# A change to a kernel

A Trainium2 kernel in raw Bass. Each change is traced through the code before it is run; then its result is given, and at the end why.

## The inputs

From the reference program:

~~~python
kernel_name = 'mk_conv_preact_d1_conv_nchw256_r2_0708f7'
_drawn_inputs = setup_inputs
def setup_inputs(seed: int=0):
    np.random.seed(seed)
    _w = jnp.asarray
    def _rec_inputs():
        import jax
        import jax.numpy as jnp
        _gk = jax.random.key(seed)
        x = 7.22e-05 + 1 * jax.random.normal(jax.random.fold_in(_gk, 1), (32, 128, 32, 32), jnp.float32)
        return x
    x = _rec_inputs()
    def _L0_conv_setup():
        import jax, jax.numpy as jnp
        import numpy as np
        EPS = 1e-05
        def _bn(x, gamma, beta, axes, ch_shape):
            mean = jnp.mean(x, axis=axes, keepdims=True)
            var = jnp.var(x, axis=axes, keepdims=True)
            xn = (x - mean) * jax.lax.rsqrt(var + EPS)
            return xn * gamma.reshape(ch_shape) + beta.reshape(ch_shape)
        key = jax.random.key(seed)
        ks = jax.random.split(key, 5)
        b, d, n1, n2 = (32, 128, 32, 32)
        k_dim, h, v = (16, 4, 32)
        n = n1 * n2
        m = n
        std_kv = 1.0 / np.sqrt(d)
        std_q = 1.0 / np.sqrt(d * k_dim)
        return {'x': jax.random.normal(ks[0], (b, d, n1, n2), jnp.float32), 'Wq': jax.random.normal(ks[1], (k_dim * h, d), jnp.float32) * std_q, 'Wk': jax.random.normal(ks[2], (k_dim, d), jnp.float32) * std_kv, 'Wv': jax.random.normal(ks[3], (v, d), jnp.float32) * std_kv, 'E': jax.random.normal(ks[4], (n, m, k_dim), jnp.float32), 'gamma_v': jnp.ones((m,), jnp.float32), 'beta_v': jnp.zeros((m,), jnp.float32), 'gamma_q': jnp.ones((k_dim,), jnp.float32), 'beta_q': jnp.zeros((k_dim,), jnp.float32)}
    _L0_conv_all = _L0_conv_setup()
    _L0_conv_in = {k: v for k, v in _L0_conv_all.items() if k in ('Wq', 'Wk', 'Wv', 'E', 'gamma_v', 'beta_v', 'gamma_q', 'beta_q')}
    del _L0_conv_all
    return {'x': x, 'L0_conv_Wq': _L0_conv_in['Wq'], 'L0_conv_Wk': _L0_conv_in['Wk'], 'L0_conv_Wv': _L0_conv_in['Wv'], 'L0_conv_E': _L0_conv_in['E'], 'L0_conv_gamma_v': _L0_conv_in['gamma_v'], 'L0_conv_beta_v': _L0_conv_in['beta_v'], 'L0_conv_gamma_q': _L0_conv_in['gamma_q'], 'L0_conv_beta_q': _L0_conv_in['beta_q']}
def setup_inputs(seed=0):
    import zlib
    import numpy as np
    out = dict(_drawn_inputs(seed))
    spreads = {'L0_conv_gamma_v': (1.0, 0.2),
     'L0_conv_beta_v': (0.0, 0.1),
     'L0_conv_gamma_q': (1.0, 0.2),
     'L0_conv_beta_q': (0.0, 0.1)}
    factors = {'L0_conv_Wk': 8.0}
    for name, (base, spread) in spreads.items():
        noise = np.random.default_rng([zlib.crc32(name.encode()), seed]).standard_normal(out[name].shape)
        drawn = base * np.exp(spread * noise) if base else spread * noise
        out[name] = jnp.asarray(drawn.astype(out[name].dtype))
    for name, factor in factors.items():
        out[name] = (out[name] * factor).astype(out[name].dtype)
    return out
~~~

## The kernel

This version passes the check below. Parts that the changes do not touch are left out, as marked.

~~~python
import concourse.bass as bass
from concourse import mybir
from contextlib import ExitStack
def lambda_conv_kernel(nc: bass.Bass, x, Wq, Wk, Wv, E, gamma_v, beta_v, gamma_q, beta_q, out):
    f32 = mybir.dt.float32
    f32r = mybir.dt.float32r
    ALU = mybir.AluOpType
    ACT = mybir.ActivationFunctionType
    AX = mybir.AxisListType
    P = 128
    B, C, H, W = x.shape
    D = C
    J = H * W // D
    N = H * W
    KD = Wk.shape[0]
    NH = Wq.shape[0] // KD
    V = Wv.shape[0]
    A = P // V
    G = B // A
    BV = B * V
# ... lines 21 to 23 left out
    TN = P // KD
    TILES = N // TN
    PAIRS = TILES // 2
    HALF = P // 2
    BANK = 512
    MJ = J // 2
    BC = BV // 2
    NP = 7
# ... lines 32 to 42 left out
    QS = 3
# ... lines 44 to 47 left out
    def sb(name, shape, dt=f32, stack=ctx):
        return stack.enter_context(nc.sbuf_tensor(name, shape, dt))
    with ctx:
        same_k = sb("same_k", [P, P])
        row_mask = sb("row_mask", [P, TN])
        fold = sb("fold", [P, KD])
        ones = sb("ones", [P, 1])
# ... lines 55 to 66 left out
        q_stats = sb("q_stats", [P, KD, A, 6])
# ... lines 68 to 73 left out
        q_sum = sb("q_sum", [P, KD, 3])
        q_in = sb("q_in", [P, 2, TN, KD])
        q_sq = sb("q_sq", [P, KD])
        q_out = sb("q_out", [P, 2])
        q_tmp = sb("q_tmp", [P, 4])
        q_scale = sb("q_scale", [P, 1])
# ... lines 80 to 87 stand in the diff
        x_more = sb("x_more", [P, SLOTS - MAIN, J * D], stack=early)
        early.close()
        e_hi = sb("e_hi", [P, NP, MJ, TN, KD], f32r)
        e_lo = sb("e_lo", [P, NP, MJ, TN, KD], f32r)
        early = ExitStack()
        top_level = sb("top_level", [P, J // 2, G, KD], stack=early)
        level = sb("level", [P, J // 2, G, KD], stack=early)
        early.close()
        content = sb("content", [P, BV])
        early = ExitStack()
        bn6 = sb("bn6", [P, SLOTS, 2, 2, 3], stack=early)
        v_stats = sb("v_stats", [P, J, A + 1, 6], stack=early)
        early.close()
        q_blk = sb("q_blk", [P, 2 * QT, BH])
        early = ExitStack()
        ident = sb("ident", [P, P], stack=early)
        group_avg = sb("group_avg", [P, P], stack=early)
        w_rows = sb("w_rows", [PC, D], stack=early)
        w_cols = sb("w_cols", [D, PC], stack=early)
        early.close()
        head = sb("head", [P, BC])
        early = ExitStack()
        keys = sb("keys", [P, J, G, A, KD], stack=early)
        exp_sum = sb("exp_sum", [P, B * KD], stack=early)
        lam_diag = sb("lam_diag", [P, BV], stack=early)
        key_max = sb("key_max", [P, G, KD], stack=early)
        key_top = sb("key_top", [P, 1], stack=early)
# ... lines 115 to 120 stand in the diff
        v_nat = sb("v_nat", [P, J, BV], stack=early)
        inner = ExitStack()
        x_main = sb("x_main", [P, MAIN, J * D], stack=inner)
        x_t = sb("x_t", [D, 2, J * C], stack=inner)
        q_nat = sb("q_nat", [P, QS, J, KD, G, NH], stack=inner)
        inner.close()
        t_raw = sb("t_raw", [P, 3, MJ, BC], stack=early)
        early.close()
# ... lines 129 to 142 stand in the diff
        FIRST_SLOTS = ((0, 1, 2, 3), (4, 5, 6, 0), (1, 2, 3, 4))
        def raw_block(t, half, col):
            return t[:, half * MJ:(half + 1) * MJ, col * BC:(col + 1) * BC]
        def value_raw(i):
            return (raw_block(v_nat, 0, 0), t_raw[:, 1], t_raw[:, 0], raw_block(v_nat, 0, 1),
                    raw_block(v_nat, 1, 0), t_raw[:, 2], raw_block(v_nat, 1, 1))[i]
        def value_lo(i):
            return (raw_block(b_lo, 0, 0), t_lo[:, 1], t_lo[:, 0], raw_block(b_lo, 0, 1),
                    raw_block(b_lo, 1, 0), t_lo[:, 2], raw_block(b_lo, 1, 1))[i]
        def value_hi(i):
            return v_hi[:, V_HI_SLOT[i]]
        def e_block(tile, half):
            return e_nat[:, tile * TN:(tile + 1) * TN, half * MJ * KD:(half + 1) * MJ * KD
                         ].rearrange("p n (j k) -> p j n k", j=MJ)
# ... lines 157 to 173 left out
        def sem(name):
            return ctx.enter_context(nc.semaphore(name))
# ... lines 176 to 195 left out
        q_stats_done = sem("q_stats_done")
        q_stored = [sem(f"q_stored{i}") for i in range(QS)]
# ... lines 198 to 206 left out
        exp_summed = sem("exp_summed")
        v_var_ready = sem("v_var_ready")
        v_rstd_ready = sem("v_rstd_ready")
        v_affine = sem("v_affine")
        v_normed = sem("v_normed")
        v_normed_act = sem("v_normed_act")
        t_ready = sem("t_ready")
        v_hi_first = sem("v_hi_first")
        v_hi_ready = sem("v_hi_ready")
# ... lines 216 to 222 stand in the diff
        lam_zeroed = sem("lam_zeroed")
        lam_masked = sem("lam_masked")
        lam_spread = sem("lam_spread")
        content_ready = sem("content_ready")
        q_moments = sem("q_moments")
# ... lines 228 to 234 left out
        e_lo_ready = sem("e_lo_ready")
# ... lines 236 to 240 left out
        res_loaded = sem("res_loaded")
# ... lines 242 to 250 left out
        def _(sp):
            def load_x(b, i):
                sp.dma_start(x_in(i), x_v[:, bass.ds(b, 1), :]).then_inc(x_loaded[i], 16)
            def held(value):
                return value if isinstance(value, int) else sp.snap(value)
            def load_e(p, tile):
                n = held(p * (2 * TN) + tile * TN)
                sp.dma_start(e_nat[:, tile * TN:(tile + 1) * TN], e_v[:, bass.ds(n, TN), :]).then_inc(e_loaded[tile], 16)
            def next_e(p):
                sp.wait_ge(e_lo_ready, p * NP + NP - 1)
                load_e(p + 1, 1)
                sp.wait_ge(e_lo_ready, p * NP + NP)
                load_e(p + 1, 0)
# ... lines 264 to 266 left out
            def load_res(grp, half):
                at = held(grp * GN)
                for a in range(A):
                    sp.dma_start(res[a * V:(a + 1) * V, :, half, :],
                                 x_q[:, a * G * NH:(a + 1) * G * NH, bass.ds(at, GN)]).then_inc(res_loaded, 16)
            def store_res(grp, half, begin=0, end=GN, rows=range(G * NH)):
                at = held(grp * GN + begin)
                for a in range(A):
                    sp.dma_start(out_q[:, a * G * NH + rows.start:a * G * NH + rows.stop, bass.ds(at, end - begin)],
                                 res[a * V:(a + 1) * V, rows.start:rows.stop, half, begin:end]).then_inc(res_stored, 16)
            def store_q(a):
                sp.wait_ge(proj_read, 8 * a + 8)
                sp.dma_start(q_dram[:, a], q_nat[:, a % QS].rearrange("p j k g h -> p (j k) (g h)")
                             ).then_inc(q_stored[a % QS], 16)
            for i in range(GB // 2):
                load_x(i, i)
            sp.dma_start(w_rows[0:QC, :], Wq).then_inc(weights_loaded, 16)
            sp.dma_start(w_rows[QC:QC + KC, :], Wk).then_inc(weights_loaded, 16)
            sp.dma_start(w_rows[QC + KC:PC, :], Wv).then_inc(weights_loaded, 16)
            for i in range(GB // 2, SLOTS):
                load_x(i, i)
            sp.dma_start(gam_v[:, :], gamma_v.rearrange("(p j) -> p j", j=J)).then_inc(params_loaded, 16)
            sp.dma_start(bet_v[:, :], beta_v.rearrange("(p j) -> p j", j=J)).then_inc(params_loaded, 16)
            for n in range(TN):
                sp.dma_start(gam_q[n * KD:(n + 1) * KD, :], gamma_q.rearrange("(k a) -> k a", a=1)).then_inc(params_loaded, 16)
                sp.dma_start(bet_q[n * KD:(n + 1) * KD, :], beta_q.rearrange("(k a) -> k a", a=1)).then_inc(params_loaded, 16)
            for b in range(B - SLOTS):
                sp.wait_ge(x_transposed, b + 1)
                load_x(b + SLOTS, b % SLOTS)
                if b % G == 2 and b > G:
                    store_q(b // G - 1)
            load_e(0, 0)
            load_e(0, 1)
            store_q(A - 2)
            store_q(A - 1)
            next_e(0)
            for i in range(QS):
                sp.wait_ge(q_stored[i], 16 * len(range(i, A, QS)))
# ... lines 305 to 314 stand in the diff
            sp.wait_ge(res_added, 2)
            store_res(0, 0)
            def even_loads(p, grp, half):
                next_e(p)
                sp.wait_ge(res_added, p)
                store_res(grp - 1, 1 - half)
            def odd_loads(p, grp, half, queries=True):
                next_e(p)
                sp.wait_ge(res_stored, grp * (16 * A))
                load_res(grp + 1, 1 - half)
                if queries:
                    sp.wait_ge(q_diag_ready, p + 1)
                    load_q(grp + 2, half)
            odd_loads(3, 1, 1)
            sp.wait_ge(queried, PPB)
            with sp.Fori(1, BLOCKS - 1) as blk:
                for half in range(2):
                    even_loads(blk * PPB + 2 * half, blk * 2 + half, half)
                    odd_loads(blk * PPB + 2 * half + 1, blk * 2 + half, half)
# ... lines 334 to 336 left out
            sp.wait_ge(res_added, PAIRS - 1)
            store_res(GROUPS - 1, 1, 0, 2 * TN)
            sp.wait_ge(res_added, PAIRS)
            store_res(GROUPS - 1, 1, 2 * TN, GN, range(0, G * NH // 2))
            sp.wait_ge(res_added, PAIRS + 1)
            store_res(GROUPS - 1, 1, 2 * TN, GN, range(G * NH // 2, G * NH))
            sp.wait_ge(res_stored, (GROUPS + 2) * 16 * A)
        @block.gpsimd
        def _(pool):
            steps = [0]
            def link(ins):
                steps[0] += 1
                ins.then_inc(pool_step, 1)
                pool.wait_ge(pool_step, steps[0])
            pool.memset(ident[:], 0.0).then_inc(memsets, 1)
            pool.memset(group_avg[:], 1.0 / (4 * GN_C)).then_inc(memsets, 1)
            pool.memset(row_mask[:], 1.0).then_inc(memsets, 1)
            pool.memset(ones[:], 1.0).then_inc(consts, 1)
# ... lines 355 to 362 left out
            pool.affine_select(out=row_mask[:], in_=row_mask[:], compare_op=ALU.is_ge, fill=0.0, base=0,
                               pattern=[[-KD, TN]], channel_multiplier=1).then_inc(memsets, 1)
# ... lines 365 to 367 left out
            pool.affine_select(out=row_mask[:], in_=row_mask[:], compare_op=ALU.is_ge, fill=0.0, base=KD - 1,
                               pattern=[[KD, TN]], channel_multiplier=-1).then_inc(consts, 1)
            pool.memset(ones_sq[:], 1.0).then_inc(ones_ready, 1)
            pool.memset(lam_diag[:], 0.0).then_inc(lam_zeroed, 1)
            def norm_images(k):
# ... lines 373 to 378 left out
                ins = pool.tensor_tensor(gn_bias[:, sl], gn_out[:, sl, 1], gn_rstd[:, sl], ALU.mult)
# ... lines 380 to 383 left out
                for i in range(sl.start, sl.stop):
                    xi = x_in(i)
                    pool.tensor_scalar(xi, xi, gn_rstd[:, i:i + 1], gn_bias[:, i:i + 1],
                                       ALU.mult, ALU.add).then_inc(x_normed, 1)
            def shift_keys(a):
                pool.wait_ge(key_spread_ready, a + 1)
                pool.tensor_tensor(keys[:, :, :, a], keys[:, :, :, a], key_spread[:].unsqueeze(1).to_broadcast([P, J, G, KD]),
                                   ALU.subtract).then_inc(keys_shifted, 1)
            def sum_keys(a):
                pool.wait_ge(keys_exp, a + 1)
                if a > 0:
                    pool.wait_ge(exp_summed, a)
# ... lines 396 to 398 left out
                pool.tensor_tensor(of_a, level[:, 0], level[:, 1], ALU.add).then_inc(exp_summed, 1)
            def values_rstd(part):
                js = slice(V_PARTS[part].start, V_PARTS[part].stop)
                pool.wait_ge(v_var_ready, part + 1)
                pool.tensor_tensor(v_rstd[:, js], v_var[:, js], minus_half[:, js], ALU.pow).then_inc(v_rstd_ready, 1)
            def first_lo(n):
                pool.wait_ge(e_hi_ready, n + 1 if n < 3 else NP)
                pool.tensor_tensor(e_lo[:, FIRST_SLOTS[0][n]], first_block(n), e_hi[:, FIRST_SLOTS[0][n]].bitcast(f32),
                                   ALU.subtract).then_inc(e_lo_ready, 1 if n < 3 else 4)
# ... lines 408 to 410 left out
            def e_sums(p, first=False):
                pool.wait_ge(e_loaded[1], p * 16 + 16)
                if not first:
                    pool.wait_ge(e_lo_ready, p * NP - NP + 3)
# ... lines 415 to 417 left out
                pool.tensor_tensor(s_buf[:, 1], s_buf[:, 0], e_block(0, 0), ALU.subtract).then_inc(s_ready, 1)
                a21 = e_block(1, 0)
                pool.tensor_tensor(a21, e_block(0, 0), a21, ALU.subtract).then_inc(s_ready, 1)
            def e_last_sum(p):
                pool.wait_ge(e_lo_ready, p * NP + 5)
                pool.wait_ge(s_ready, p * 4 - 4 * PLAIN + 2)
                a12 = e_block(0, 1)
                pool.tensor_tensor(a12, a12, s_buf[:, 1], ALU.subtract).then_inc(s_ready, 1)
# ... lines 426 to 458 left out
        def _(act):
# ... lines 460 to 476 left out
            def exp_keys(a):
                act.wait_ge(keys_shifted, a + 1)
                nc.scalar.activation(keys[:, :, :, a], keys[:, :, :, a], ACT.Exp).then_inc(keys_exp, 1)
            def first_hi(p, n):
# ... lines 481 to 484 left out
                if (p, n) in ((2, 1), (2, 2)):
                    act.wait_ge(first_summed, 4)
# ... lines 487 to 490 left out
            def split_hi(p, i):
# ... lines 492 to 497 left out
                if isinstance(p, int) and p == PLAIN:
                    if i in (1, 2):
                        act.wait_ge(half_done, 3)
                    else:
                        act.wait_ge(first_summed, 12 if i in (3, 4) else 8)
# ... lines 503 to 505 left out
            def first_values_hi(c):
                nc.scalar.activation(v_hi[:, c, 0], v_nat[:, 0, c * BC:(c + 1) * BC], ACT.Identity, bias=v_shift[:, 0:1],
                                     scale=v_scale[:, 0:1]).then_inc(v_hi_first if c == 0 else v_hi_ready, 1)
            def values_hi(j):
                s = (0, 4)[j // MJ]
                nc.scalar.activation(v_hi[:, s:s + 2, j % MJ], v_nat[:, j].rearrange("p (c v) -> p c v", c=2), ACT.Identity,
                                     bias=v_shift[:, j:j + 1], scale=v_scale[:, j:j + 1]).then_inc(v_hi_ready, 1)
            def normalise(j):
                act.wait_ge(v_hi_ready, j + 1)
                nc.scalar.activation(v_nat[:, j], v_nat[:, j], ACT.Identity, bias=v_shift[:, j:j + 1],
                                     scale=v_scale[:, j:j + 1]).then_inc(v_normed_act, 1)
            def t_hi(i, n):
                act.wait_ge(t_ready, n)
                nc.scalar.activation(value_hi(i), value_raw(i), ACT.Copy).then_inc(t_hi_ready, 1)
# ... lines 520 to 526 left out
            for a in range(A):
                if a >= QS:
                    act.wait_ge(q_stored[a % QS], 16 * (a // QS))
                    act.wait_ge(q_stats_done, a - QS + 1)
                for i in range(G):
# ... lines 532 to 539 left out
                    elif a > 0:
                        read_proj(8 * a - 1, a - 1, G - 1, (a - 1) % QS)
# ... lines 542 to 547 left out
            read_proj(B - 1, A - 1, G - 1, (A - 1) % QS)
            exp_keys(2)
            act.wait_ge(v_affine, 1)
            first_values_hi(0)
            first_values_hi(1)
            values_hi(1)
# ... lines 554 to 569 stand in the diff
            nc.scalar.activation(content[:], ps_b[:, 1], ACT.Copy).then_inc(content_ready, 1)
            def norm_queries(p, i, part):
                if part.start == 0:
                    if i % 2 == 0:
                        act.wait_ge(q_blk_loaded[i // 2], (p // PPB) * 16 + 16)
                    if i % 2 == 0 and not (isinstance(p, int) and p == 0):
# ... lines 576 to 578 left out
                for n in part:
                    ins = nc.scalar.activation(to[:, n], of, ACT.Identity, bias=q_shift_n[:, n:n + 1], scale=q_scale_n[:, n:n + 1])
                if part.stop == TN:
# ... lines 582 to 594 left out
            act.wait_ge(q_stored[0], 32)
            act.wait_ge(q_stats_done, A)
            t_hi(1, 2)
            t_hi(2, 2)
            first_hi(2, 3)
            act.wait_ge(q_affine, 1)
            norm_queries(0, 0, ALL)
# ... lines 602 to 609 stand in the diff
            for i in range(PLAIN, PPB):
                pair(i, i, False)
            with act.Fori(1, BLOCKS - 1) as blk:
                for i in range(PPB):
                    pair(blk * PPB + i, i, False)
            for i in range(PPB):
                pair((BLOCKS - 1) * PPB + i, i, i == PPB - 1)
        @block.vector
        def _(dve):
            steps = [0]
            def link(ins):
                steps[0] += 1
                ins.then_inc(dve_step, 1)
                dve.wait_ge(dve_step, steps[0])
            dve.wait_ge(consts, 6)
            link(nc.vector.tensor_reduce(fold[:], ident[:].rearrange("p (m k) -> p k m", k=KD), AX.X, ALU.add))
            nc.vector.tensor_copy(same_k[:].rearrange("p (m k) -> p m k", k=KD),
                                  fold[:].unsqueeze(1).to_broadcast([P, TN, KD])).then_inc(same_k_ready, 1)
            def gn_moments(k, part=None, halves=range(2)):
                b, count = BATCHES[k]
                part = part or range(count)
# ... lines 631 to 642 left out
                nc.vector.tensor_scalar(sets[:, :, 2], sets[:, :, 2], 4.0 / (J * D), EPS, ALU.mult, ALU.add).then_inc(gn_stats, 1)
# ... lines 644 to 653 left out
            def some_query_stats(a, ks):
                dve.wait_ge(proj_read, 8 * a + 8)
                for k in ks:
                    ins = nc.vector.bn_stats(q_stats[:, k, a], q_nat[:, a % QS, :, k].rearrange("p j g h -> p j (g h)"))
                return ins
            def split_lo(p, i):
                dve.wait_ge(e_hi_ready, p * NP + i + 1)
                nc.vector.tensor_tensor(e_lo[:, i], e_source(i), e_hi[:, i].bitcast(f32),
                                        ALU.subtract).then_inc(e_lo_ready, 1)
            def first_lo(p, n):
                if (p, n) == (1, 0):
                    dve.wait_ge(e_lo_ready, NP)
                dve.wait_ge(e_hi_ready, p * NP + (n + 1 if n < 3 else NP))
                nc.vector.tensor_tensor(e_lo[:, FIRST_SLOTS[p][n]], first_block(n), e_hi[:, FIRST_SLOTS[p][n]].bitcast(f32),
                                        ALU.subtract).then_inc(e_lo_ready, 1 if n < 3 else 4)
            def value_split_lo(i):
                nc.vector.tensor_tensor(value_lo(i), value_raw(i), value_hi(i).bitcast(f32),
                                        ALU.subtract).then_inc(v_lo_ready, 1)
            def t_split_lo(i, n):
                dve.wait_ge(t_hi_ready, n)
                nc.vector.tensor_tensor(value_lo(i), value_raw(i), value_hi(i).bitcast(f32),
                                        ALU.subtract).then_inc(t_lo_ready, 1)
# ... lines 676 to 682 left out
            def keys_top(a):
# ... lines 684 to 687 left out
                nc.vector.tensor_scalar(key_diag[:], ident[:], key_top[:], None, ALU.mult).then_inc(key_diag_ready, 1)
# ... lines 689 to 729 left out
            some_query_stats(0, range(14, KD)).then_inc(q_stats_done, 1)
# ... lines 731 to 742 left out
            some_query_stats(1, range(10, KD)).then_inc(q_stats_done, 1)
# ... lines 744 to 748 left out
            def evacuate_head(p, odd):
                dve.wait_ge(product_done, p * NP - PLAIN * NP + 1)
                ins = nc.vector.tensor_tensor(head[:], BANK_OF[odd][0], content[:, 0:BC], ALU.add)
                if odd:
                    for t in range(2):
                        ins = nc.vector.tensor_tensor(pos[:, odd, t, BC:BV], bank_d, content[:, BC:BV], ALU.add)
# ... lines 755 to 782 left out
            def evacuate_first(p):
                for n, (bank, t, col) in enumerate(BANKS[n] for n in FINISH[p]):
                    cols = (left, right)[col]
                    dve.wait_ge(first_summed, p * 4 + n + 1)
                    if n == 0 and p > 1:
                        dve.wait_ge(queried, p - 1)
                    nc.vector.tensor_tensor(pos[:, p % 2, t, cols], bank, content[:, cols], ALU.add
                                            ).then_inc(evacuated, 4 if n == 0 else 1)
            def add_out(p):
                if p % 2 == 0:
                    dve.wait_ge(res_loaded, (p // 2 + 1) * (16 * A))
                dve.wait_ge(queried, p + 1)
                r = res[:, :, (p // 2) % 2, (p % 2) * 2 * TN:(p % 2 + 1) * 2 * TN].rearrange("v f (t n) -> v f t n", t=2)
                s = ps_b[:, 0, 0:BANK].rearrange("v (t f n) -> v f t n", t=2, n=TN)
                nc.vector.tensor_tensor(r, s, r, ALU.add).then_inc(res_added, 1)
            def add_group(p, half):
                dve.wait_ge(res_loaded, p * (8 * A) + 16 * A)
                dve.wait_ge(queried, p + 2)
                r = res[:, :, half].rearrange("v f (t n) -> v f t n", t=4)
                s = ps_b[:, 0].rearrange("v (t f n) -> v f t n", t=4, n=TN)
                nc.vector.tensor_tensor(r, s, r, ALU.add).then_inc(res_added, 2)
            def add_half(p, half):
                dve.wait_ge(queried, p + 1 + half)
                rows = slice(half * G * NH // 2, (half + 1) * G * NH // 2)
                r = res[:, :, (p // 2) % 2, (p % 2) * 2 * TN:(p % 2 + 1) * 2 * TN].rearrange("v f (t n) -> v f t n", t=2)
                s = ps_b[:, 0, half * BANK:(half + 1) * BANK].rearrange("v (t f n) -> v f t n", t=2, n=TN)
# ... lines 809 to 828 stand in the diff
                link(nc.vector.tensor_tensor(sets[:, :, :, 0], sets[:, :, :, 1], sets[:, :, :, 1], ALU.mult))
                link(nc.vector.tensor_reduce(q_sum[:], sets.rearrange("p k n s -> p k s n"), AX.X, ALU.add))
                link(nc.vector.scalar_tensor_tensor(q_sq[:], q_sum[:, :, 2], 1.0 / (G * J * NH // 2), q_sum[:, :, 0], ALU.mult, ALU.add))
                nc.vector.tensor_copy(q_in[:, 0], q_sum[:, :, 1].unsqueeze(1).to_broadcast([P, TN, KD]))
                nc.vector.tensor_copy(q_in[:, 1], q_sq[:].unsqueeze(1).to_broadcast([P, TN, KD])).then_inc(q_moments, 1)
            def query_affine():
                dve.wait_ge(q_averaged, 1)
                link(nc.vector.tensor_copy(q_out[:], q_ps))
                link(nc.vector.tensor_tensor(q_tmp[:, 2:3], q_out[:, 0:1], q_out[:, 0:1], ALU.mult))
                link(nc.vector.tensor_tensor(q_tmp[:, 0:1], q_out[:, 1:2], q_tmp[:, 2:3], ALU.subtract))
                nc.vector.tensor_scalar(q_tmp[:, 0:1], q_tmp[:, 0:1], EPS, None, ALU.add).then_inc(q_var_ready, 1)
                dve.wait_ge(q_rstd_ready, 1)
                link(nc.vector.tensor_tensor(q_scale[:], q_tmp[:, 1:2], gam_q[:], ALU.mult))
                link(nc.vector.tensor_tensor(q_tmp[:, 3:4], q_out[:, 0:1], q_scale[:], ALU.mult))
                link(nc.vector.tensor_tensor(q_shift[:], bet_q[:], q_tmp[:, 3:4], ALU.subtract))
                nc.vector.tensor_scalar(q_scale_n[:], row_mask[:], q_scale[:], None, ALU.mult)
                nc.vector.tensor_scalar(q_shift_n[:], row_mask[:], q_shift[:], None, ALU.mult).then_inc(q_affine, 1)
            value_stats(A - 1, A - 1, range(G - 2))
            def affine(part):
                js = slice(V_PARTS[part].start, V_PARTS[part].stop)
                dve.wait_ge(params_loaded, 16 * (2 + 2 * TN))
                dve.wait_ge(v_rstd_ready, part + 1)
                link(nc.vector.tensor_tensor(v_scale[:, js], v_rstd[:, js], gam_v[:, js], ALU.mult))
                link(nc.vector.tensor_tensor(v_tmp[:, js], v_mv[:, js, 0], v_scale[:, js], ALU.mult))
                nc.vector.tensor_tensor(v_shift[:, js], bet_v[:, js], v_tmp[:, js], ALU.subtract).then_inc(v_affine, 1)
            for part, js in enumerate(V_PARTS):
# ... lines 855 to 859 left out
                link(ins)
# ... lines 861 to 863 left out
            def normalise(j):
                dve.wait_ge(v_affine, 1)
                dve.wait_ge(v_hi_ready, j + 1)
                nc.vector.tensor_scalar(v_nat[:, j], v_nat[:, j], v_scale[:, j:j + 1], v_shift[:, j:j + 1],
                                        ALU.mult, ALU.add).then_inc(v_normed, 1)
            keys_max(A - 1)
            normalise(0)
            keys_top(A - 1)
            normalise(1)
            dve.wait_ge(key_top_spread, A)
            dve.wait_ge(keys_shifted, A - 1)
            nc.vector.tensor_tensor(keys[:, :, :, A - 1], keys[:, :, :, A - 1],
# ... lines 876 to 882 stand in the diff
            dve.wait_ge(q_stored[2], 16)
            dve.wait_ge(q_stats_done, A - 1)
# ... lines 885 to 914 stand in the diff
            evacuate_first(1)
            add_out(0)
            for n in range(3):
                split_lo(PLAIN, n)
            add_out(1)
            t_split_lo(3, 3)
            t_split_lo(5, 4)
            evacuate_first(2)
# ... lines 923 to 975 left out
        def _(pe):
# ... lines 977 to 1027 left out
            for a in range(A):
                for i in range(G):
# ... lines 1030 to 1039 left out
                        turn_key_max(TURNED_AT[b], b - 1)
                    if b in SPREAD_AT:
                        pe.wait_ge(key_spread_ready, SPREAD_AT[b] + 1)
                    if b not in (0, 2):
                        project(b - 1, (i - 1) % G)
                    if b in AVERAGE_AT:
# ... lines 1046 to 1070 stand in the diff
                pe.wait_ge(lam_masked, G)
                for s in range(B // TN):
                    cols = slice(s * TN * V, (s + 1) * TN * V)
                    ins = nc.tensor.matmul(ps_b[:, 1, cols], same_k[:], lam_diag[:, cols], start=True, stop=True)
                ins.then_inc(lam_spread, 1)
            def average_queries():
                pe.wait_ge(q_moments, 1)
                pe.wait_ge(lam_masked, G)
                pe.wait_ge(content_ready, 1)
                for s in range(2):
                    ins = nc.tensor.matmul(q_ps[:, s:s + 1], q_in[:, s].rearrange("p n k -> p (n k)"), inv_p[:],
# ... lines 1082 to 1084 left out
            def plain_sums(p, j, passes, last=False, only=None):
                half, slots_of = j // MJ, FIRST_SLOTS[p]
                order = FINISH[p] if j == J - 1 or p == 0 else FINISH[p - 1]
                for at, (bank, tile, col) in enumerate(BANKS[n] for n in order):
                    if only is not None and at not in only:
                        continue
# ... lines 1091 to 1096 stand in the diff
                    if p > 0 and j == 0:
                        pe.wait_ge(evacuated, p * NP - NP + (4, 5, 6, 7)[at])
                    for n, (e, v) in enumerate(((e_hi, hi), (e_lo, hi), (e_hi, lo))):
                        if n in passes:
                            ins = nc.tensor.matmul(bank, e[:, slot, j % MJ].rearrange("p n k -> p (n k)"), v,
                                                   start=(j == 0 and n == 0), stop=(j == J - 1 and n == 2),
                                                   skip_group_check=True)
                    if last:
                        ins.then_inc(first_summed, 1)
                return ins
            def product(p, odd, i, first=False, js=range(MJ)):
                pe.wait_ge(e_lo_ready, p * NP + i + 1)
# ... lines 1109 to 1111 left out
                hi, lo = value_hi(i), value_lo(i)
                for j in js:
                    for n, (e, v) in enumerate(((e_hi, hi), (e_lo, hi), (e_hi, lo))):
# ... lines 1115 to 1119 left out
            def query_images(odd, bank, groups=range(G)):
                for t in range(2):
                    for g in groups:
                        for a in range(A):
                            cols = slice((g * A + a) * V, (g * A + a + 1) * V)
                            to = bank * BANK + (t * G + g) * V
                            ins = nc.tensor.matmul(ps_b[a * V:(a + 1) * V, 0, to:to + V], pos[:, odd, t, cols],
                                                   q_diag[:, odd, t, (a * G + g) * V:(a * G + g + 1) * V], start=True, stop=True)
# ... lines 1128 to 1140 left out
                    product(p + 2, 0, 1)
                query_images(1, 1).then_inc(queried, 2)
            def query_half(p, half):
                pe.wait_ge(evacuated, p * NP + NP - 1 + half)
                pe.wait_ge(q_diag_ready, p + 1)
# ... lines 1146 to 1168 stand in the diff
                ins = plain_sums(0, j, (2,))
            ins.then_inc(half_done, 1)
            spread_content()
            for at in range(4):
                pe.wait_ge(v_lo_ready, (3, 3, 4, 4)[at])
                for j in range(MJ, J):
                    plain_sums(0, j, (2,), last=(j == J - 1), only=(at,))
            def plain_pair(p):
                pe.wait_ge(e_lo_ready, p * NP + 2)
                for j in range(MJ):
                    ins = plain_sums(p, j, (0, 1, 2))
                    if p == 1 and j == MJ - 2:
# ... lines 1181 to 1186 stand in the diff
                    plain_sums(p, j, (0, 1, 2))
                if p == 1:
                    query(0, first=True)
                plain_sums(p, J - 1, (0, 1, 2), last=True)
            plain_pair(1)
# ... lines 1192 to 1233 left out
~~~

## The check

Each version is built for the chip and then run in the instruction-level simulator with its race detector on. The run must end, and the outputs must be finite and agree with the reference within bounds. A version can fail by a data race, a semaphore race, a deadlock, NaN or inf, wrong values, a read of memory that it has not written, or a refusal by the build. The simulator fills memory that was never written with NaN and refuses most reads of bytes that still belong to an earlier tile.

## Change 1, to the kernel above

~~~diff
--- before.py
+++ after.py
@@ -80,8 +80,7 @@
         q_shift = sb("q_shift", [P, 1])
         q_scale_n = sb("q_scale_n", [P, TN])
         q_shift_n = sb("q_shift_n", [P, TN])
-        inv_sum = sb("inv_sum", [P, B // TN])
-        inv_mask = sb("inv_mask", [P, B // TN, A])
+        inv_sum = sb("inv_sum", [P, G])
         e_nat = sb("e_nat", [P, 2 * TN, J * KD])
         s_buf = sb("s_buf", [P, 2, MJ, TN, KD])
         early = ExitStack()
@@ -115,6 +114,9 @@
         key_diag = sb("key_diag", [P, P], stack=early)
         key_spread = sb("key_spread", [P, G, KD], stack=early)
         early.close()
+        early = ExitStack()
+        first_b21_lo = sb("first_b21_lo", [P, MJ, BC], f32r, stack=early)
+        early.close()
         res = sb("res", [P, G * NH, 2, GN])
         q_diag = sb("q_diag", [P, 2, 2, B * NH * TN])
         early = ExitStack()
@@ -129,14 +131,19 @@
         b_lo = sb("b_lo", [P, J, BV], f32r)
         t_lo = sb("t_lo", [P, 3, MJ, BC], f32r)
         v_hi = sb("v_hi", [P, NP, MJ, BC], f32r)
+        early = ExitStack()
+        skipped = sb("skipped", [P, 2, BV], stack=early)
+        first_b22_lo = sb("first_b22_lo", [P, MJ, BC], f32r, stack=early)
+        early.close()
         pos = sb("pos", [P, 2, 2, BV])
         ps_a = ctx.enter_context(nc.psum_tensor("ps_a", [P, 2, BV], f32))
         ps_b = ctx.enter_context(nc.psum_tensor("ps_b", [P, 2, BV], f32))
         q_dram = nc.dram_tensor("q_dram", (C, A, J * KD, G * NH), f32).ap()
         bank_a, bank_b, bank_c = ps_a[:, 0, 0:BANK], ps_a[:, 0, BANK:BV], ps_a[:, 1, 0:BANK]
         bank_d = ps_a[:, 1, BANK:BV]
-        sum_ps, q_ps = ps_b[:, 0, P:P + B // TN], ps_b[:, 0, 0:2]
+        sum_ps, q_ps = ps_b[:, 0, P:P + G], ps_b[:, 0, 0:2]
         gn_ps = ps_b[:, 1, 0:GB * 12]
+        lam_ps = ps_b[:, 0, BANK:BANK + G * V]
         turned_ps, spread_ps = ps_b[:, 0, 0:P], ps_b[:, 0, P:2 * P]
         V_HI_SLOT = [0, 2, 3, 1, 4, 6, 5]
         B12_HI_SLOT, B12_LO_SLOT = 1, 6
@@ -216,7 +223,7 @@
         v_lo_ready = sem("v_lo_ready")
         t_hi_ready = sem("t_hi_ready")
         t_lo_ready = sem("t_lo_ready")
-        lam_half = sem("lam_half")
+        lam_part = sem("lam_part")
         half_done = sem("half_done")
         first_summed = sem("first_summed")
         lam_summed = sem("lam_summed")
@@ -305,10 +312,10 @@
             sp.wait_ge(v_var_ready, 2)
             load_q(0, 0)
             load_q(1, 1)
-            sp.wait_ge(lam_summed, 1)
+            next_e(1)
+            sp.wait_ge(first_summed, 8)
             load_res(0, 0)
             load_res(1, 1)
-            next_e(1)
             next_e(2)
             sp.wait_ge(q_diag_ready, 2)
             load_q(2, 0)
@@ -554,16 +561,15 @@
             act.wait_ge(v_affine, 2)
             values_hi(2)
             values_hi(3)
+            act.wait_ge(q_stored[1], 16)
+            act.wait_ge(q_stats_done, 2)
+            values_hi(4)
             normalise(3)
             normalise(2)
             exp_keys(3)
-            act.wait_ge(q_stored[1], 16)
-            act.wait_ge(q_stats_done, 2)
-            values_hi(4)
             for j in range(5, J):
                 values_hi(j)
                 normalise(j - 1)
-            normalise(J - 1)
             for n in range(4):
                 first_hi(1, n)
             act.wait_ge(lam_spread, 1)
@@ -602,8 +608,8 @@
             norm_queries(1, 1, ALL)
             for n in range(3):
                 split_hi(PLAIN, n)
-            t_hi(3, 4)
-            t_hi(5, 3)
+            t_hi(3, 3)
+            t_hi(5, 4)
             norm_queries(2, 2, ALL)
             for n in range(3, NP - 1):
                 split_hi(PLAIN, n)
@@ -809,20 +815,17 @@
                 nc.vector.tensor_tensor(r[:, rows], s[:, rows], r[:, rows], ALU.add).then_inc(res_added, 1)
             def lam_scale():
                 dve.wait_ge(lam_summed, 1)
-                link(nc.vector.reciprocal(inv_sum[:], sum_ps))
-                masks = row_mask[:].rearrange("p (h a) -> p h a", a=A)
-                for half in range(2):
-                    rows = slice(half * HALF, (half + 1) * HALF)
-                    ins = nc.vector.tensor_tensor(inv_mask[rows], inv_sum[rows].unsqueeze(2).to_broadcast([HALF, B // TN, A]),
-                                                  masks[rows, half].unsqueeze(1).to_broadcast([HALF, B // TN, A]), ALU.mult)
+                for a in range(A):
+                    rows = slice(a * V, a * V + KD)
+                    ins = nc.vector.reciprocal(inv_sum[rows], sum_ps[rows])
                 link(ins)
                 dve.wait_ge(lam_zeroed, 1)
-                for half in range(2):
-                    rows = slice(half * HALF, (half + 1) * HALF)
-                    nc.vector.tensor_tensor(
-                        lam_diag[rows].rearrange("p (s h a v) -> p h s a v", h=2, a=A, v=V)[:, half],
-                        ps_b[rows].rearrange("p i (s f) -> p (i s) f", s=2)[:, :, 0:P].rearrange("p s (a v) -> p s a v", v=V),
-                        inv_mask[rows].unsqueeze(3).to_broadcast([HALF, B // TN, A, V]), ALU.mult).then_inc(lam_masked, G // 2)
+                for a in range(A):
+                    rows = slice(a * V, a * V + KD)
+                    nc.vector.tensor_tensor(lam_diag[rows].rearrange("p (g a v) -> p a g v", a=A, v=V)[:, a],
+                                            lam_ps[rows].rearrange("p (g v) -> p g v", v=V),
+                                            inv_sum[rows].unsqueeze(2).to_broadcast([KD, G, V]), ALU.mult
+                                            ).then_inc(lam_masked, G // A)
             def query_moments():
                 dve.wait_ge(q_stats_done, A)
                 sets = q_stats[:].rearrange("p k a (e s) -> p k (a e) s", s=3)
@@ -876,7 +879,6 @@
                                     spread_ps.rearrange("p (g k) -> p g k", k=KD).unsqueeze(1).to_broadcast([P, J, G, KD]),
                                     ALU.subtract).then_inc(keys_shifted, 1)
             some_query_stats(2, range(12, KD)).then_inc(q_stats_done, 1)
-            some_query_stats(A - 1, range(0, 4))
             dve.wait_ge(v_normed, 2)
             dve.wait_ge(v_normed_act, 2)
             nc.vector.tensor_tensor(t_raw[:, 0], raw_block(v_nat, 0, 1), raw_block(v_nat, 0, 0), ALU.subtract).then_inc(t_ready, 1)
@@ -885,30 +887,39 @@
             nc.vector.tensor_tensor(v_hi[:, B12_LO_SLOT], raw_block(v_nat, 0, 1), v_hi[:, B12_HI_SLOT].bitcast(f32),
                                     ALU.subtract).then_inc(v_lo_ready, 1)
             dve.wait_ge(t_ready, 1)
-            dve.wait_ge(lam_half, 1)
+            dve.wait_ge(lam_part, 2)
             nc.vector.tensor_tensor(raw_block(b_lo, 0, 0), raw_block(v_nat, 0, 0), v_hi[:, 0].bitcast(f32),
                                     ALU.subtract).then_inc(v_lo_ready, 1)
-            dve.wait_ge(v_normed_act, J - 2)
+            dve.wait_ge(v_affine, 2)
+            normalise(J - 1)
+            some_query_stats(A - 1, range(0, 6))
+            dve.wait_ge(v_normed, 3)
+            dve.wait_ge(v_normed_act, J - 3)
+            dve.wait_ge(lam_part, 4)
+            dve.wait_ge(exp_summed, A)
+            nc.vector.tensor_tensor(first_b21_lo[:], raw_block(v_nat, 1, 0), value_hi(4).bitcast(f32),
+                                    ALU.subtract).then_inc(v_lo_ready, 1)
+            lam_scale()
+            nc.vector.tensor_tensor(first_b22_lo[:], raw_block(v_nat, 1, 1), value_hi(6).bitcast(f32),
+                                    ALU.subtract).then_inc(v_lo_ready, 1)
+            for n in range(4):
+                first_lo(1, n)
             nc.vector.tensor_tensor(t_raw[:, 1], raw_block(v_nat, 1, 1), t_raw[:, 0], ALU.subtract).then_inc(t_ready, 1)
-            dve.wait_ge(t_ready, 2)
-            nc.vector.tensor_tensor(t_raw[:, 2], raw_block(v_nat, 1, 0), t_raw[:, 1], ALU.subtract).then_inc(t_ready, 1)
+            dve.wait_ge(content_ready, 1)
+            evacuate_first(0)
             dve.wait_ge(v_lo_ready, 1)
             b12 = raw_block(v_nat, 0, 1)
             nc.vector.tensor_tensor(b12, raw_block(v_nat, 1, 1), b12, ALU.subtract).then_inc(t_ready, 1)
-            dve.wait_ge(t_ready, 4)
-            dve.wait_ge(lam_half, 2)
-            value_split_lo(4)
-            lam_scale()
+            dve.wait_ge(t_ready, 3)
             value_split_lo(6)
-            for n in range(4):
-                first_lo(1, n)
-            dve.wait_ge(content_ready, 1)
-            evacuate_first(0)
-            some_query_stats(A - 1, range(4, KD)).then_inc(q_stats_done, 1)
+            some_query_stats(A - 1, range(6, KD)).then_inc(q_stats_done, 1)
             query_moments()
             for n in range(3):
                 first_lo(2, n)
+            nc.vector.tensor_tensor(t_raw[:, 2], raw_block(v_nat, 1, 0), t_raw[:, 1], ALU.subtract).then_inc(t_ready, 1)
+            dve.wait_ge(t_ready, 4)
             query_affine()
+            value_split_lo(4)
             t_split_lo(1, 1)
             t_split_lo(2, 2)
             first_lo(2, 3)
@@ -1046,25 +1057,27 @@
                         gn_average(AVERAGE_AT[b], b - 1)
             project(B - 1, G - 1)
             warm(30)
-            def lambda_half(half):
-                if half == 0:
+            def lambda_part(part):
+                if part == 0:
                     pe.wait_ge(keys_exp, A)
-                for j in range(half * MJ, half * MJ + MJ):
-                    if j < 2:
-                        pe.wait_ge(v_normed, j + 1)
-                    else:
-                        pe.wait_ge(v_normed_act, 2 if j < MJ else j - 1)
-                    for s in range(B // TN):
-                        for h in range(2):
-                            g = 2 * s + h
-                            ins = nc.tensor.matmul(ps_b[h * HALF:(h + 1) * HALF, s // 2, (s % 2) * BANK:(s % 2) * BANK + P],
-                                                   keys[:, j, g].rearrange("p a k -> p (a k)"), v_nat[:, j, g * P:(g + 1) * P],
-                                                   start=(j == 0), stop=(j == J - 1))
-                ins.then_inc(lam_half, 1)
+                    pe.wait_ge(v_normed, 2)
+                else:
+                    pe.wait_ge(v_normed_act, (0, 2, 4, 5)[part])
+                if part == A - 1:
+                    pe.wait_ge(v_normed, 3)
+                for j in (2 * part, 2 * part + 1):
+                    for g in range(G):
+                        for a in range(A):
+                            ins = nc.tensor.matmul(lam_ps[a * V:a * V + KD, g * V:(g + 1) * V], keys[:, j, g, a],
+                                                   v_nat[:, j, (g * A + a) * V:(g * A + a + 1) * V],
+                                                   start=(j == 0 and g == 0), stop=(j == J - 1), skip_group_check=True)
+                ins.then_inc(lam_part, 1)
             def sum_lambdas():
                 pe.wait_ge(exp_summed, A)
-                for s in range(B // TN):
-                    ins = nc.tensor.matmul(sum_ps[:, s:s + 1], exp_sum[:, s * P:(s + 1) * P], ones[:], start=True, stop=True)
+                for g in range(G):
+                    for a in range(A):
+                        ins = nc.tensor.matmul(sum_ps[a * V:a * V + KD, g:g + 1],
+                                               exp_sum[:, (g * A + a) * KD:(g * A + a + 1) * KD], ones[:], start=True, stop=True)
                 ins.then_inc(lam_summed, 1)
             def spread_content():
                 pe.wait_ge(same_k_ready, 1)
@@ -1091,6 +1104,8 @@
                     hi = v_hi[:, (0, 4)[half] + col, j % MJ]
                     if j < MJ and col == 1:
                         lo = v_hi[:, B12_LO_SLOT, j]
+                    elif j >= MJ and p < 2 - col:
+                        lo = (first_b21_lo, first_b22_lo)[col][:, j % MJ]
                     else:
                         lo = b_lo[:, j, col * BC:(col + 1) * BC]
                     slot = slots_of[2 * half + tile]
@@ -1146,23 +1161,20 @@
                 pe.wait_ge(res_added, p)
                 query_images(p % 2, half, range(half * G // 2, (half + 1) * G // 2)).then_inc(queried, 1)
             pe.wait_ge(e_lo_ready, 2)
-            for j in range(MJ):
+            for j in range(J):
                 if j == 0:
                     pe.wait_ge(v_hi_first, 1)
                     plain_sums(0, j, (0, 1), only=(0, 1))
+                if j == MJ:
+                    pe.wait_ge(e_lo_ready, NP)
                 pe.wait_ge(v_hi_ready, j + 1)
                 plain_sums(0, j, (0, 1), only=(2, 3) if j == 0 else None)
-                if j == 0:
+                if j == 1:
                     turn_key_max(A - 1, B)
-                if j == 1:
+                if j == 2:
                     spread_key_top(A - 1)
-            lambda_half(0)
-            pe.wait_ge(e_lo_ready, NP)
-            for j in range(MJ, J):
-                pe.wait_ge(v_hi_ready, j + 1)
-                plain_sums(0, j, (0, 1))
-                if j == MJ + 1:
-                    lambda_half(1)
+                if j >= MJ:
+                    lambda_part(j - MJ)
             sum_lambdas()
             pe.wait_ge(v_lo_ready, 2)
             for j in range(MJ):
@@ -1181,6 +1193,7 @@
                         average_queries()
                 ins.then_inc(half_done, 1)
                 pe.wait_ge(e_lo_ready, p * NP + NP)
+                pe.wait_ge(v_lo_ready, (0, 5, 6)[p])
                 if p == 2:
                     query(1)
                 for j in range(MJ, J - 1):
~~~

### Trace

1. Inventory, in diff order.
 - `inv_sum` becomes [P, G] and `inv_mask` goes.
 - `first_b21_lo` is placed over the start of `keys`. `skipped` and `first_b22_lo` are placed under `pos`.
 - `sum_ps` becomes 8 columns of ps_b bank 0. `lam_ps` is 256 columns of ps_b bank 1.
 - `lam_half` becomes `lam_part`.
 - SP: `next_e(1)` moves ahead of the res loads, which now wait on `first_summed` 8.
 - ACT: `values_hi(4)` moves earlier, `normalise(J - 1)` leaves, and the `t_hi(3/5)` counts swap.
 - DVE: `lam_scale` is rewritten; value splits, t sums and query stats are reordered.
 - PE: `lambda_part`, `sum_lambdas`, the `lo` choice in `plain_sums`, the first-pair loop, and a `v_lo_ready` wait in `plain_pair`.

2. Constants: J=8, KD=16, V=32, A=4, G=8, BV=1024, TN=8, MJ=4, BC=512, B//TN=4. Persistent space shrinks: 16+64 bytes become 32. The overlays are 8 KiB inside `keys`/`res` and 16 KiB inside `pos`, so neither raises the top.

3. Layout of the lambda blocks. `keys[:, j, g, a]` is [128,16] and `v_nat` columns are (g*4+a)*32. The output is partitions 32a..32a+15, columns 32g..32g+31. The old code took image 8*a+g from the same places. `exp_sum[:, (g*A+a)*KD ...]` matches the old order, in which 128 columns held 8 images. Output starts 0/32/64/96 are legal column tiles.

4. Do the `start` flags lose a partial sum? `start=(j == 0 and g == 0)` fires once per quadrant a, before any g>0 block there. The Trainium skill's PSUM page says such a matmul clears the bits of the whole bank on the quadrants it writes, and a later one without the flag overwrites where the bit is clear. So g=1..7 overwrite at j=0 and add at j=1..7. Between parts the PE runs only `plain_sums`, into ps_a. `turn_key_max` and `spread_key_top` run at j=1 and 2, before part 0 at j=4, and use bank 0. Nothing clears bank 1 midway.

5. `lam_scale`. The reciprocals cover rows 32a..32a+15, exactly those `sum_lambdas` wrote; rows 16..31 of each quadrant are neither written nor read. The multiply has shapes [16,8,32] on all sides and one PSUM input. Its destination row is 32a+k, and `same_k` sums rows of equal p mod 16, so k is kept. Off-block elements stay at the Pool memset zero, behind `lam_zeroed`. Four increments of G//A=2 give 8, the G that `spread_content` awaits. `link(ins)` on the fourth reciprocal covers the earlier ones on an in-order engine.

6. Normalisation counts. ACT gives `v_normed_act` 1 (j=3), 2 (j=2), 3 (j=4), 4 (j=5), 5 (j=6). DVE gives `v_normed` 1, 2 and then 3 for j=7. Part 0 waits `v_normed` 2; part 1 waits act 2; part 2 waits 4 (j=4,5); part 3 waits 5 and `v_normed` 3 (j=6,7). Every row is covered. DVE `normalise(7)` waits `v_affine` 2 and `v_hi_ready` 8, so ACT has finished reading raw row 7.

7. Could `values_hi(4)` hit live q_nat bytes earlier than before? The waits `q_stored[1], 16` and `q_stats_done, 2` moved with it and still precede it.

8. First stretch, looking for a cycle. PE j=1 needs `v_hi_ready` 2 and j=2 needs 3, both issued by ACT before it needs anything from the A-1 keys. Turn and spread then feed DVE `keys_top` and the subtract, then `exp_keys(3)`. PE j=4 needs `v_hi_ready` 5, now ahead of `exp_keys(3)`. `lambda_part(0)` waits `keys_exp` 4. DVE blocks on `lam_part` 2, which needs ACT `values_hi(5)` but no later DVE work. `lam_part` 4 needs `normalise(7)`, which DVE issues before waiting for it. Pool's order is left out; its printed waits do not name lambda semaphores.

9. `first_b21_lo` lies on `keys` bytes 0..8191. DVE writes it after `lam_part` 4 (PE reads done) and `exp_summed` 4 (Pool reads done). `exp_sum` and `lam_diag` begin 16 KiB and 18 KiB in, beyond it.

10. `first_b22_lo` lies on the second 8 KiB of `pos`, which is `pos[:, 1]`. What was there before? From `v_nat`'s start, `v_hi` spans 56–112 KiB. `q_nat` is 48 KiB, and the slot waits place slot 1 on v_hi slots 4 and 5, so slot 2 is 104–120 KiB, consistent with MAIN=8. MAIN's line is left out. `skipped` covers 112–120, leaving 120–128 without an earlier tenant under that placement. `evacuate_first(0)` writes `pos[:, 0]`. `evacuate_first(1)` writes `pos[:, 1]` only after `first_summed` 5, when pair 0's reads have completed.

11. `v_lo_ready` order: 1 B12 lo, 2 b11 lo, 3 first_b21, 4 first_b22, 5 split(6), 6 split(4). Pair 0 waits 2, then (3,3,4,4), the same column order as before. Pair 1 takes b21 from the side copy and b22 from `b_lo`, and waits 5. Pair 2 takes both from `b_lo` and waits 6.

12. In-place overwrites. `b_lo` shares `v_nat`'s bytes. `t_raw1` reads v(1,1), b12 reads v(1,1) and overwrites v(0,1), then `wait_ge(t_ready, 3)` precedes split(6). `t_raw2` reads v(1,0) and `t_raw1`; the removed wait on 2 is replaced by that wait on 3. `wait_ge(t_ready, 4)` precedes split(4). PE lambda reads ended at `lam_part` 4. Events are now t0, t1, b12, t2, so `t_hi(3, 3)` and `t_hi(5, 4)` name the right counts, and `t_hi_ready` 3 and 4 match `t_split_lo(3, 3)` and `(5, 4)`.

13. Removed SP wait `lam_summed, 1`. `load_res` overwrites `first_b21_lo`, last read in pair 1. `first_summed` 8 comes from pair 1's last matmuls, and PE had already passed `exp_summed` 4, so old `keys` readers are covered too.

14. Does that wait close a cycle? Pair 1's end needs `query(0)`, hence `q_affine` and `load_q(0,0)`, issued earlier. DVE's `first_lo(2, ...)`, ahead of `query_affine`, needs e for pair 2, which comes from `next_e(1)`; this is now before the wait. That call needs `e_lo_ready` 14 from `first_lo(1, ...)`, ahead of `evacuate_first(0)`. `res_loaded` is first needed in `add_out(0)`, after `evacuate_first(1)`. No cycle.

15. PSUM engine overlap. While DVE reads sum_ps and lam_ps, PE writes ps_a until `lam_masked` 8 releases `spread_content`. `sum_lambdas` writes over spread_ps only after `exp_summed` 4, which follows DVE's read. No bank is shared.

16. Query stats: `range(0, 6)` and `range(6, KD)` cover all 16, and the increment sits on the last.

17. Weighing: no fault was found. The riskiest access is the write of `first_b21_lo` over `keys` and its replacement by `res`, closed by `lam_part` 4 with `exp_summed` A and by `wait_ge(first_summed, 8)`. Residual doubt lies in the omitted lines. The forecast is a pass.

Verdict before the run: it passes the check (chance of passing: 88 in 100).

### Result

The version failed with a semaphore race.

~~~text
SemaphoreRace: DVE (I-2053) waits for semaphore $180 res_loaded >= 64, which can be met by SP (I-150) (incremented it to 16), SP (I-151) (incremented it to 32), SP (I-152) (incremented it to 48), SP (I-153) (incremented it to 64) and also by SP (I-154) (incremented it to 80), SP (I-155) (incremented it to 96), SP (I-156) (incremented it to 112), SP (I-157) (incremented it to 128): on hardware the wait may pass after either.
~~~

## Trying a fix

DVE's wait for `res_loaded` >= 64 is the one in `add_out(0)`: (0 // 2 + 1) * (16 * A) = 64. SP I-150 to I-153 are the four DMAs of `load_res(0, 0)`; I-154 to I-157 are those of `load_res(1, 1)`, issued directly behind. The packets of a DMA may spread over engines, so increments of the second load can fill the count while the first is still landing. The change moved both loads behind `next_e(1)` and `wait_ge(first_summed, 8)`. Before, they preceded the e loads of pair 2, and DVE likely reached `add_out(0)` only after those loads had landed, with all eight increments behind them; that chain runs partly through left-out lines. A repair can order the second load's increments after the first's or after DVE's wait. A wait on SP between the two calls does so without moving them back.

~~~diff
--- before.py
+++ after.py
@@ -316,4 +316,5 @@
             sp.wait_ge(first_summed, 8)
             load_res(0, 0)
+            sp.wait_ge(res_loaded, 16 * A)
             load_res(1, 1)
             next_e(2)
~~~

I-154 to I-157 now follow the full 64 from I-150 to I-153, so `add_out(0)` cannot count them in place of its own load. No cycle arises: the four awaited DMAs are already issued and need nothing more from SP. No total changes, and group 1 still waits for 128. `load_res(2, 0)` remains behind `res_stored` 64 and `next_e(3)`. The remaining risk is a second race that the stopped run did not reach. Chance of passing: 85 in 100.

The patched version passed the check.

The pass confirms the order: SP now issues `load_res(1, 1)` only once the first four DMAs have counted 64. That cures the fault; the patched version was not run on a chip. It gives up the overlap of the two res loads and holds `next_e(2)` back behind the first. A wait for 128 in `add_out(0)` would also do. The earlier protection by pair 2's e loads remains likely, as the try says, and was not tested.

## Why change 1 failed

Where DMAs raise a semaphore, a wait for a count that the waiter does not already know to be reached is safe only if each increment outside it is ordered after the wait or after the increments that it counts. The Trainium skill's DMA page gives the ground: completion is not FIFO per issuing engine, and another in-flight DMA on a shared semaphore can fill a count.

Before the change, the protection was likely `first_lo(2, n)`, which consumes pair 2's e loads ahead of `add_out(0)`. The data of `next_e(2)` is first needed at `split_lo(PLAIN, n)`, behind it.

A chip could be harmed: the add could read stale `res`.

The trace in hindsight. The forecast was wrong. Step 14 went past the place: "`res_loaded` is first needed in `add_out(0)`, after `evacuate_first(1)`. No cycle." It asked only whether the wait could be reached, never which increments could meet it. Step 13 checked the moved loads only for the bytes under `res`, not for the increments of `res_loaded`.

The printed lines were enough to see two adjacent `load_res` calls against a wait for half their total. Step 14 even noted that `next_e(1)` "is now before the wait", but used it only against deadlock.

Steps 5, 6 and 11 hold, and the patched version passes with their lines untouched. Step 17's forecast fails because no step had listed those increments.

To carry over. When a change moves DMAs that share one semaphore, list every increment that may be in flight at each wait below their total, and check whether a later load on the same queue, consumed before that wait, was what had ordered them.
